# A change to a kernel

A Trainium2 kernel in raw Bass. Each change is traced through the code before it is run; then its result is given, and at the end why.

## The inputs

The reference program's inputs, by name, type and shape:

~~~text
x: float32 [8, 1024, 640]
ctx_2048: float32 [8, 64, 1024]
fside_Bx4x4_0: float32 [8, 4, 4]
L0_xattn_w_q: float32 [640, 640]
L0_xattn_w_k: float32 [1024, 640]
L0_xattn_w_v: float32 [1024, 640]
L0_xattn_w_k_ip: float32 [1024, 640]
L0_xattn_w_v_ip: float32 [1024, 640]
L0_xattn_w_out: float32 [640, 640]
L0_xattn_b_out: float32 [640]
~~~

## The kernel

This version passes the check below. Parts that the changes do not touch are left out, as marked.

~~~python
from contextlib import ExitStack
import concourse.bass as bass
from concourse import mybir
F32 = mybir.dt.float32
F32R = mybir.dt.float32r
ACT = mybir.ActivationFunctionType
ALU = mybir.AluOpType
AX = mybir.AxisListType
P = 128
HEADS, DH = 20, 32
NIP = 8
BOXES = 4
NEG = -10000.0
GRID = 32
GQ = 512
GT = GQ // P
RING = 4
LOADS = 6
def attention_kernel(nc, xT_dram, textT, ipT, bbox, w_q, w_k, w_v, w_k_ip, w_v_ip, w_out, b_out, grid_x, grid_y, outT):
    B, D, S = xT_dram.shape
    C, TT = textT.shape
    TI = ipT.shape[1]
    NTEXT = TT // B
    KEYS = NTEXT + NIP
    KD, KC = D // P, C // P
    GPB = S // GQ
    NG = B * GPB
    TPB = S // P
    HPT = P // DH
    PAIRS = HEADS // 2
    HP = P // 2
    CW = HPT * KEYS
    SW = HEADS * KEYS
    UNITS = GT * SW // 512
    HALF = D // 2
    PB = 2 * NTEXT
    NPB = B // 2
    SCALE = float(DH) ** -0.5
    x_half = xT_dram.rearrange("b (k p) (h q) -> h b p k q", p=P, q=GQ)
    out_half = outT.rearrange("b (m p) (h q) -> h b m p q", p=P, q=GQ)
    k_scratch = nc.dram_tensor("k_scratch", (P, B, KD * KEYS), F32).ap()
    v_scratch = nc.dram_tensor("v_scratch", (B, KEYS, D), F32).ap()
    whole = ExitStack()
    with whole:
        def sb(name, shape, dt=F32, stack=whole):
            return stack.enter_context(nc.sbuf_tensor(name, shape, dt))
        def sem(name):
            return whole.enter_context(nc.semaphore(name))
        bank = [whole.enter_context(nc.psum_tensor(f"bank{i}", [P, 512], F32)) for i in range(8)]
# ... lines 50 to 64 left out
        l_bank = bank[6:8]
        def wait(eng, s, value):
            if not (isinstance(value, int) and value <= 0):
                eng.wait_ge(s, value)
        def three(dst, a_hi, a_lo, b_hi, b_lo, first, last):
            nc.tensor.matmul(dst, a_hi, b_hi, start=first, stop=False)
            nc.tensor.matmul(dst, a_hi, b_lo, start=False, stop=False)
            return nc.tensor.matmul(dst, a_lo, b_hi, start=False, stop=last)
        def x_tile(t, k):
            return t[:, k * GQ:(k + 1) * GQ]
        def x_hi_part(act, g, u, k):
            nc.scalar.activation(x_tile(xT_hi, k), xin[:, u, k, :], ACT.Copy).then_inc(xT_hi_done, 1)
        def x_lo_part(dve, g, u, k):
            dve.wait_ge(xT_hi_done, KD * g + k + 1)
            nc.vector.tensor_tensor(x_tile(xT_lo, k), xin[:, u, k, :], x_tile(xT_hi, k).bitcast(F32), ALU.subtract).then_inc(xT_lo_done, 1)
        def q_steps(pe, g, m, k0=0, k1=KD):
            cols = slice(m * P, (m + 1) * P)
            for k in range(k0, k1):
                if m == 0:
                    pe.wait_ge(xT_lo_done, KD * g + k + 1)
                ins = three(l_bank[(m + 1) % 2][:], wq_hi[:, k, cols], wq_lo[:, k, cols], x_tile(xT_hi, k), x_tile(xT_lo, k), k == 0, k == KD - 1)
            if k1 == KD:
                ins.then_inc(q_ready, 1)
        def q_hi_part(act, g, m):
            act.wait_ge(q_ready, KD * g + m + 1)
            nc.scalar.activation(qT_hi[:, m, :], l_bank[(m + 1) % 2][:], ACT.Copy).then_inc(q_hi_done, 1)
        def q_lo_part(dve, g, m):
            dve.wait_ge(q_hi_done, KD * g + m + 1)
            nc.vector.tensor_tensor(qT_lo[:, m, :], l_bank[(m + 1) % 2][:], qT_hi[:, m, :].bitcast(F32), ALU.subtract).then_inc(q_lo_done, 1)
        def k_head(t, j):
            return t[j * DH:(j + 1) * DH, :, j, :]
        def k_hi_part(act, b):
            act.wait_ge(k_raw_loaded, 16 * (b + 1))
            for j in range(HPT):
                nc.scalar.activation(k_head(k_hi, j), k_raw[j * DH:(j + 1) * DH, :, :], ACT.Copy).then_inc(k_hi_built, 1)
        def k_lo_part(dve, b):
            for j in range(HPT):
                dve.wait_ge(k_hi_built, HPT * b + j + 1)
                nc.vector.tensor_tensor(k_head(k_lo, j), k_raw[j * DH:(j + 1) * DH, :, :], k_head(k_hi, j).bitcast(F32), ALU.subtract).then_inc(k_built, 1)
        def load_k(sp, b):
            sp.dma_start(k_raw[:].rearrange("p m k -> p (m k)"), k_scratch[:, b, :]).then_inc(k_raw_loaded, 16)
        setup = ExitStack()
        with setup:
# ... lines 108 to 124 left out
            def stream(name, k, ring=True):
                ring_place.append(len([r for r in ring_place if r is not None]) if ring else None)
                chunks.append((name, k))
# ... lines 128 to 140 left out
            def slot(name, k):
                return ring_place[chunks.index((name, k))] % RING
# ... lines 143 to 158 left out
            mask_step, v_stored, k_stored = sem("mask_step"), sem("v_stored"), sem("k_stored")
            def wait_lo(eng, name, k):
                c = chunks.index((name, k))
                eng.wait_ge(w_lo_done[c % 2], c // 2 + 1)
            REST = D - 512
            IP_BANKS = ((1, 0, 512), (7, 512, 512 + 2 * REST), (0, 512 + 2 * REST, 2 * D))
            with nc.Block() as block:
                @block.sync
                def _(sp):
                    def load_chunk(c):
                        if c >= LOADS:
                            wait_lo(sp, *chunks[c - LOADS])
                        name, k = chunks[c]
                        sp.dma_start(w_raw[:, c % LOADS, :], weights[name][k * P:(k + 1) * P, :]).then_inc(w_loaded[c % LOADS], 16)
                    for k in range(KC):
                        if k >= RING:
                            sp.wait_ge(ctx_lo_done, k - RING + 1)
                        sp.dma_start(ctx_raw[:, k % RING, 0:TT], textT[k * P:(k + 1) * P, :]).then_inc(ctx_loaded[k % RING], 16)
                        sp.dma_start(ctx_raw[:, k % RING, TT:TT + TI], ipT[k * P:(k + 1) * P, :]).then_inc(ctx_loaded[k % RING], 16)
                        load_chunk(k)
                        if k == RING - 1:
                            sp.dma_start(bias[:], b_out).then_inc(small_loaded, 16)
                            sp.dma_start(boxes[:].rearrange("p n f -> p (n f)"),
                                         bbox.rearrange("(o b) m f -> o (b m f)", o=1).broadcast_to([P, B * BOXES * 4])).then_inc(small_loaded, 16)
                            sp.dma_start(gx[:], grid_x).then_inc(small_loaded, 16)
                            sp.dma_start(gy[:], grid_y).then_inc(small_loaded, 16)
                    for c in range(KC, KC + LOADS + RING - 1):
                        load_chunk(c)
                    v_pairs = v_scratch.rearrange("(i j) k d -> j k i d", j=2)
                    sp.wait_ge(v_text_act, NPB)
                    sp.wait_ge(v_text_dve, NPB)
                    for j in range(2):
                        sp.dma_start(v_pairs[j, 0:NTEXT, :, :], v_text[j * NTEXT:(j + 1) * NTEXT, :, :]).then_inc(v_stored, 16)
                    for c in range(KC + LOADS + RING - 1, len(chunks)):
                        load_chunk(c)
                    sp.wait_ge(k_ipT_act, 1)
                    sp.wait_ge(k_text_act, (KD + 1) // 2)
                    sp.wait_ge(k_text_dve, KD // 2)
                    sp.dma_start(k_scratch.rearrange("p b n -> p (b n)"), k_all[:].rearrange("p b m k -> p (b m k)")).then_inc(k_stored, 16)
                    sp.wait_ge(ip_added, 3)
                    for b in range(B):
                        sp.dma_start(v_scratch[b, NTEXT:KEYS, :], v_ip[b * NIP:(b + 1) * NIP, :]).then_inc(v_stored, 16)
                    sp.wait_ge(k_stored, 16)
                    load_k(sp, 0)
                    sp.wait_ge(v_stored, 16 * (2 + B))
                @block.gpsimd
                def _(pool):
                    nc.gpsimd.memset(ident[:], 0.0).then_inc(ident_zeroed, 1)
                    pool.wait_ge(ident_zeroed, 1)
                    nc.gpsimd.affine_select(out=ident[:], in_=ident[:], compare_op=ALU.not_equal, fill=1.0, base=0,
                                            pattern=[[-1, P]], channel_multiplier=1).then_inc(ident_made, 1)
                    for buf in (k_hi, k_lo):
                        nc.gpsimd.memset(buf[:].rearrange("p m j k -> p (m j k)").bitcast(F32), 0.0).then_inc(k_zeroed, 1)
                    for c in range(1, len(chunks), 2):
                        hi, lo = split_dst(c)
                        pool.wait_ge(w_hi_done, c + 1)
                        nc.gpsimd.tensor_tensor(lo, w_raw[:, c % LOADS, :], hi.bitcast(F32), ALU.subtract).then_inc(w_lo_done[1], 1)
                @block.scalar
                def _(act):
                    def round_chunk(c):
                        act.wait_ge(w_loaded[c % LOADS], 16 * (c // LOADS + 1))
                        r = ring_place[c]
                        if r is not None and r >= RING:
                            r -= RING
                            if r < KC - 1:
                                act.wait_ge(w_used, r + 1)
                            elif r == KC - 1:
                                act.wait_ge(v_text_ready, 2 * NPB)
                            else:
                                k, of_ip = divmod(r - KC, 3)
                                act.wait_ge(w_used, KC - 1 + 3 * k + (3 if of_ip else 1))
                        nc.scalar.activation(split_dst(c)[0], w_raw[:, c % LOADS, :], ACT.Copy).then_inc(w_hi_done, 1)
                    for k in range(KC):
                        act.wait_ge(ctx_loaded[k % RING], 32 * (k // RING + 1))
                        nc.scalar.activation(ctxT_hi[:, k, :], ctx_raw[:, k % RING, 0:TT], ACT.Copy)
                        nc.scalar.activation(ipT_parts[:, k, 0, :], ctx_raw[:, k % RING, TT:TT + TI], ACT.Copy).then_inc(ctx_hi_done, 1)
                        round_chunk(k)
                    for c in range(KC, KC + RING - 1):
                        round_chunk(c)
                    act.dma_start(xin[:, 0, :, :], x_half[0, 0]).then_inc(x_loaded[0], 16)
                    for i in range(NPB):
                        act.wait_ge(v_text_ready, 2 * i + 1)
                        nc.scalar.activation(v_text[:, i, 0:HALF], bank[2 * i][0:PB, 0:HALF], ACT.Copy).then_inc(v_text_act, 1)
                    for c in range(KC + RING - 1, WO0):
                        round_chunk(c)
                        if chunks[c][0] == "q":
                            if chunks[c][1] == 0:
                                act.wait_ge(x_loaded[0], 16)
                            x_hi_part(act, 0, 0, chunks[c][1])
                    for n, (i, c0, c1) in enumerate(IP_BANKS):
                        act.wait_ge(ip_ready, n + 1)
                        nc.scalar.activation(ip_part[:, c0:c1], bank[i][TI:P, 0:c1 - c0], ACT.Copy).then_inc(ip_moved, 1)
                    for m in reversed(range(0, KD, 2)):
                        act.wait_ge(k_text_ready, KD)
                        nc.scalar.activation(k_all[:, :, m, 0:NTEXT], bank[2 + m][:, 0:TT].rearrange("p (b k) -> p b k", b=B),
                                             ACT.Copy, scale=SCALE).then_inc(k_text_act, 1)
                    act.wait_ge(k_ipT_ready, 1)
                    nc.scalar.activation(k_all[:, :, :, NTEXT:KEYS].rearrange("p b m k -> p m b k"),
                                         bank[1][:, 0:KD * TI].rearrange("p (m b k) -> p m b k", b=B, k=NIP), ACT.Copy, scale=SCALE).then_inc(k_ipT_act, 1)
                    act.dma_start(xin[:, 1, :, :], x_half[1, 0]).then_inc(x_loaded[1], 16)
                    for m in range(KD):
                        round_chunk(WO0 + m)
                        if m < KD - 1:
                            q_hi_part(act, 0, m)
                        if m == KD - 3:
                            act.wait_ge(k_zeroed, 2)
                            k_hi_part(act, 0)
                @block.vector
                def _(dve):
                    def lo_chunk(c):
                        if c % 2 == 0:
                            hi, lo = split_dst(c)
                            dve.wait_ge(w_hi_done, c + 1)
                            nc.vector.tensor_tensor(lo, w_raw[:, c % LOADS, :], hi.bitcast(F32), ALU.subtract).then_inc(w_lo_done[0], 1)
                    def make_mask():
                        steps = [0]
                        def step(ins):
                            ins.then_inc(mask_step, 1)
                            steps[0] += 1
                            dve.wait_ge(mask_step, steps[0])
                        def edge(f, cols=None):
                            e = boxes[:, :, f]
                            return e if cols is None else e.unsqueeze(2).broadcast_to([P, B * BOXES, cols])
# ... lines 282 to 297 left out
                    for k in range(KC):
                        dve.wait_ge(ctx_hi_done, k + 1)
                        nc.vector.tensor_tensor(ctxT_lo[:, k, :], ctx_raw[:, k % RING, 0:TT], ctxT_hi[:, k, :].bitcast(F32), ALU.subtract)
                        nc.vector.tensor_tensor(ipT_parts[:, k, 1, :], ctx_raw[:, k % RING, TT:TT + TI], ipT_parts[:, k, 0, :].bitcast(F32), ALU.subtract).then_inc(ctx_lo_done, 1)
                        lo_chunk(k)
                        if k == RING:
# ... lines 304 to 306 left out
                    for i in range(NPB):
                        dve.wait_ge(v_text_ready, 2 * i + 2)
                        nc.vector.tensor_copy(v_text[:, i, HALF:D], bank[2 * i + 1][0:PB, 0:HALF]).then_inc(v_text_dve, 1)
                    for c in range(KC + RING - 1, WO0):
                        lo_chunk(c)
                        if chunks[c][0] == "q":
                            x_lo_part(dve, 0, 0, chunks[c][1])
                    for n, (i, c0, c1) in enumerate(IP_BANKS):
                        dve.wait_ge(ip_moved, n + 1)
                        if i == 7:
                            nc.vector.tensor_tensor(v_ip[:, 512:D], bank[i][0:TI, 0:REST], ip_part[:, c0:c0 + REST], ALU.add)
                            nc.vector.tensor_tensor(k_ip[:, 512:D], bank[i][0:TI, REST:2 * REST], ip_part[:, c0 + REST:c1], ALU.add).then_inc(ip_added, 1)
                        else:
                            nc.vector.tensor_tensor((k_ip if i else v_ip)[:, 0:512], bank[i][0:TI, 0:512], ip_part[:, c0:c1], ALU.add).then_inc(ip_added, 1)
                    for m in range(1, KD, 2):
                        dve.wait_ge(k_text_ready, m + 1)
                        nc.vector.tensor_scalar(k_all[:, :, m, 0:NTEXT], bank[2 + m][:, 0:TT].rearrange("p (b k) -> p b k", b=B),
                                                SCALE, None, ALU.mult).then_inc(k_text_dve, 1)
                    for m in range(KD):
                        lo_chunk(WO0 + m)
# ... lines 327 to 331 left out
                def _(pe):
                    for k in range(KC):
# ... lines 334 to 336 left out
                        for n in range(2 * NPB):
# ... lines 338 to 340 left out
                            if k == KC - 1:
                                ins.then_inc(v_text_ready, 1)
                        if k < KC - 1:
                            ins.then_inc(w_used, 1)
                    def text_keys(k, tiles):
                        wait_lo(pe, "k", k)
                        s = slot("k", k)
                        for m in tiles:
                            if k == 0:
                                pe.wait_ge(v_text_dve if m % 2 else v_text_act, (2 + m) // 2 + 1)
                            rows = slice(m * P, (m + 1) * P)
                            ins = three(bank[2 + m][:, 0:TT], w_hi[:, s, rows], w_lo[:, s, rows], ctxT_hi[:, k, :], ctxT_lo[:, k, :], k == 0, k == KC - 1)
                            if k == KC - 1:
                                ins.then_inc(k_text_ready, 1)
                        if k < KC - 1:
                            ins.then_inc(w_used, 1)
                    def ip_keys_values(k):
                        wait_lo(pe, "v_ip", k)
# ... lines 359 to 361 left out
                        for i, c0, c1 in IP_BANKS:
                            if k == 0:
                                pe.wait_ge(v_text_dve if i % 2 else v_text_act, i // 2 + 1)
                            for part in (w_hi, w_lo):
                                if i == 7:
# ... lines 367 to 371 left out
                            if k == KC - 1:
                                ins.then_inc(ip_ready, 1)
                        if k < KC - 1:
                            ins.then_inc(w_used, 2)
                    for k in range(KC - 1):
                        text_keys(k, range(KD))
# ... lines 378 to 383 left out
                    for m in range(KD):
                        ins = nc.tensor.transpose(bank[1][:, m * TI:(m + 1) * TI], k_ip[:, m * P:(m + 1) * P], ident[0:TI, 0:TI])
                    ins.then_inc(k_ipT_ready, 1)
                    for m in range(KD):
                        if m == 0:
# ... lines 389 to 403 left out
        top, total, inv = sb("top", [P, GT, 2, HEADS]), sb("total", [P, GT, 2, HEADS]), sb("inv", [P, GT, 2, HEADS])
        s_bank, t_bank, v_bank = bank[0:4], bank[2:4], bank[4:6]
        v_raw_loaded, v_zeroed, v_hi_built, v_built = (sem(n) for n in ("v_raw_loaded", "v_zeroed", "v_hi_built", "v_built"))
        score_ready, pT_ready, pv_ready, out_ready = (sem(n) for n in ("score_ready", "pT_ready", "pv_ready", "out_ready"))
        score_copied, exp_done, res_done, pT_hi_done, pv_moved, oT_hi_done = (
            sem(n) for n in ("score_copied", "exp_done", "res_done", "pT_hi_done", "pv_moved", "oT_hi_done"))
        max_done, sum_done, inv_done, pT_lo_done, pv_added, out_done = (
            sem(n) for n in ("max_done", "sum_done", "inv_done", "pT_lo_done", "pv_added", "out_done"))
        mask_added, max_subbed, prob_done, oT_lo_done = (sem(n) for n in ("mask_added", "max_subbed", "prob_done", "oT_lo_done"))
        stored = [sem("stored0"), sem("stored1")]
        def units_for_tile(t):
            return -(-(t + 1) * SW // 512)
        def tile(t):
            return prob[:, t * SW:(t + 1) * SW].rearrange("p (h k) -> p h k", k=KEYS)
        def own_rows(p):
            return (slice(0, HP), slice(HP, P)) if p % 2 == 0 else (slice(HP, P), slice(0, HP))
        def q_ahead(before):
            return 2 if before else KD
        def q_slot(s, before):
            rest = KD - q_ahead(before)
            return [(q_ahead(before) + i // KD, i % KD) for i in range(s * rest, (s + 1) * rest)]
        def q_finished(s, before):
            return [m for m, k in q_slot(s, before) if k == KD - 1]
        def v_head(t, part, j):
            return t[j * HP:(j + 1) * HP, :, part, j * DH:(j + 1) * DH]
        def v_own(j):
            return v_raw[j * HP:(j + 1) * HP, :].rearrange("p (n c) -> p n c", n=PAIRS)[:, :, j * DH:(j + 1) * DH]
        SPANS = ((0, NTEXT), (NTEXT, KEYS))
        with nc.Block() as block:
            @block.sync
            def _(sp):
                def load_v(b):
                    wait(sp, v_built, 2 * b)
                    for h in range(2):
                        sp.dma_start(v_raw[h * KEYS:(h + 1) * KEYS, :], v_scratch[b]).then_inc(v_raw_loaded, 16)
                def group(g, u, b, stores, loads):
                    if loads and u == 0:
                        sp.wait_ge(k_built, HPT * (b + 1))
                        load_k(sp, b + 1)
                    if loads and u == 1:
                        load_v(b + 1)
                    if loads:
                        sp.wait_ge(res_done, KD * (g + 1))
                        sp.wait_ge(xT_lo_done, KD * (g + 1))
                        sp.dma_start(xin[:, u, :, :], x_half[u, b + 1]).then_inc(x_loaded[u], 16)
                    if stores:
                        for m in range(KD):
                            store(g - 1, 1 - u, b if u else b - 1, m)
                def store(g, u, b, m):
                    sp.wait_ge(out_done, KD * g + m + 1)
                    sp.dma_start(out_half[u, b, m], res[:, u, m, :]).then_inc(stored[u], 16)
                load_v(0)
                group(0, 0, 0, False, True)
                group(1, 1, 0, True, True)
                with sp.Fori(1, B - 1) as b:
                    group(2 * b, 0, b, True, True)
                    group(2 * b + 1, 1, b, True, True)
                group(NG - 2, 0, B - 1, True, False)
                group(NG - 1, 1, B - 1, True, False)
                for m in range(KD):
                    store(NG - 1, 1, B - 1, m)
                for u in range(2):
                    sp.wait_ge(stored[u], 16 * KD * NG // 2)
            @block.gpsimd
            def _(pool):
                def add_mask(g, t):
                    pool.wait_ge(score_copied, UNITS * g + units_for_tile(t))
                    ip = tile(t)[:, :, NTEXT:KEYS]
                    m = mask[:, GT * g + t, :].unsqueeze(1).broadcast_to([P, HEADS, NIP])
                    nc.gpsimd.tensor_tensor(ip, ip, m, ALU.add).then_inc(mask_added, 1)
                def sub_max(g, t):
                    pool.wait_ge(max_done, GT * g + t + 1)
                    for n, (k0, k1) in enumerate(SPANS):
                        s = tile(t)[:, :, k0:k1]
                        m = top[:, t, n, :].unsqueeze(2).broadcast_to([P, HEADS, k1 - k0])
                        ins = nc.gpsimd.tensor_tensor(s, s, m, ALU.subtract)
                    ins.then_inc(max_subbed, 1)
                def normalise(g, t):
                    pool.wait_ge(inv_done, GT * g + t + 1)
                    for n, (k0, k1) in enumerate(SPANS):
                        s = tile(t)[:, :, k0:k1]
                        r = inv[:, t, n, :].unsqueeze(2).broadcast_to([P, HEADS, k1 - k0])
                        ins = nc.gpsimd.tensor_tensor(s, s, r, ALU.mult)
                    ins.then_inc(prob_done, 1)
                def oT_part(g, m):
                    pool.wait_ge(oT_hi_done, KD * g + m + 1)
                    nc.gpsimd.tensor_tensor(oT_lo[:, m, :], o_raw[:, m % 2, :], oT_hi[:, m, :].bitcast(F32), ALU.subtract).then_inc(oT_lo_done, 1)
                def group(g, before):
                    add_mask(g, 0)
                    if before:
                        oT_part(g - 1, KD - 1)
                    add_mask(g, 1)
                    add_mask(g, 2)
                    sub_max(g, 0)
                    add_mask(g, 3)
                    for t in range(1, GT):
                        sub_max(g, t)
                    for t in range(GT):
                        normalise(g, t)
                    for m in range(KD - 1):
                        oT_part(g, m)
                nc.gpsimd.memset(v_parts[:].rearrange("p n s c -> p (n s c)").bitcast(F32), 0.0).then_inc(v_zeroed, 1)
                group(0, False)
                group(1, True)
                with pool.Fori(1, B - 1) as b:
                    group(2 * b, True)
                    group(2 * b + 1, True)
                group(NG - 2, True)
                group(NG - 1, True)
                oT_part(NG - 1, KD - 1)
            @block.scalar
            def _(act):
                def copy_scores(g, u):
                    act.wait_ge(score_ready, UNITS * g + u + 1)
                    nc.scalar.activation(prob[:, u * 512:(u + 1) * 512], s_bank[u % 4][:], ACT.Copy).then_inc(score_copied, 1)
                def exponentials(g, t):
                    act.wait_ge(max_subbed, GT * g + t + 1)
                    nc.scalar.activation(prob[:, t * SW:(t + 1) * SW], prob[:, t * SW:(t + 1) * SW], ACT.Exp).then_inc(exp_done, 1)
                def pT_part(g, p):
                    act.wait_ge(pT_ready, PAIRS * g + p + 1)
                    nc.scalar.activation(pT_hi[:, p % 2, :], t_bank[p % 2][:], ACT.Copy).then_inc(pT_hi_done, 1)
                def move_pv(g, p):
                    act.wait_ge(pv_ready, PAIRS * g + p + 1)
                    own, other = own_rows(p)
                    nc.scalar.activation(pv_part[own, :], v_bank[p % 2][other, :], ACT.Copy).then_inc(pv_moved, 1)
                def oT_part(g, m):
                    act.wait_ge(pv_added, PAIRS * g + 2 * m + 2)
                    nc.scalar.activation(oT_hi[:, m, :], o_raw[:, m % 2, :], ACT.Copy).then_inc(oT_hi_done, 1)
                def residual(g, u, b, m):
                    if m == 0:
                        wait(act, x_loaded[u], 16 * (b + 1))
                        wait(act, stored[u], 16 * KD * b)
                    nc.scalar.activation(res[:, u, m, :], xin[:, u, m, :], ACT.Identity, bias=bias[:, m:m + 1]).then_inc(res_done, 1)
                def v_hi_part(b):
                    act.wait_ge(v_zeroed, 1)
                    act.wait_ge(v_raw_loaded, 32 * (b + 1))
                    wait(act, pv_ready, PAIRS * GPB * b)
                    for j in range(2):
                        nc.scalar.activation(v_head(v_parts, 0, j), v_own(j), ACT.Copy).then_inc(v_hi_built, 1)
                def group(g, u, b, before, more):
                    def split_x(k0, k1):
                        if more:
                            if k0 == 0:
                                act.wait_ge(x_loaded[1 - u], 16 * (b + u + 1))
                                act.wait_ge(q_ready, KD * (g + 1))
                            for k in range(k0, k1):
                                x_hi_part(act, g + 1, 1 - u, k)
                    if not before:
                        split_x(0, KD)
                    for n in range(UNITS):
                        copy_scores(g, n)
                        if n == 1 and before:
                            oT_part(g - 1, KD - 1)
                    if before:
                        split_x(0, 3)
                    for t in range(GT):
                        exponentials(g, t)
                        if before and t == 0:
                            split_x(3, KD)
                        if not before and t < 3:
                            q_hi_part(act, g + 1, t)
                    for m in range(KD):
                        residual(g, u, b, m)
                    if u == 0:
                        v_hi_part(b)
                    elif more:
                        act.wait_ge(score_ready, UNITS * (g + 1))
                        k_hi_part(act, b + 1)
                    if more:
                        for m in range(0 if before else 3, q_ahead(before)):
                            q_hi_part(act, g + 1, m)
                    pT_part(g, 0)
                    pT_part(g, 1)
                    for s in range(KD):
                        if s:
                            oT_part(g, s - 1)
                        if more:
                            for m in q_finished(s, before):
                                q_hi_part(act, g + 1, m)
                        for p in (2 * s, 2 * s + 1):
                            move_pv(g, p)
                            if p + 2 < PAIRS:
                                pT_part(g, p + 2)
                q_hi_part(act, 0, KD - 1)
                group(0, 0, 0, False, True)
                group(1, 1, 0, True, True)
                with act.Fori(1, B - 1) as b:
                    group(2 * b, 0, b, True, True)
                    group(2 * b + 1, 1, b, True, True)
                group(NG - 2, 0, B - 1, True, True)
                group(NG - 1, 1, B - 1, True, False)
                oT_part(NG - 1, KD - 1)
            @block.vector
            def _(dve):
                def pT_part(g, p):
                    dve.wait_ge(pT_hi_done, PAIRS * g + p + 1)
                    nc.vector.tensor_tensor(pT_lo[:, p % 2, :], t_bank[p % 2][:], pT_hi[:, p % 2, :].bitcast(F32), ALU.subtract).then_inc(pT_lo_done, 1)
                def add_pv(g, p):
                    m, own = p // 2, own_rows(p)[0]
                    if p % 2 == 0:
                        wait(dve, oT_lo_done, KD * g + max(m - 1, 0))
                    dve.wait_ge(pv_moved, PAIRS * g + p + 1)
                    nc.vector.tensor_tensor(o_raw[own, m % 2, :], v_bank[p % 2][own, :], pv_part[own, :], ALU.add).then_inc(pv_added, 1)
                def maxima(g, t):
                    dve.wait_ge(mask_added, GT * g + t + 1)
                    for n, (k0, k1) in enumerate(SPANS):
                        ins = nc.vector.tensor_reduce(top[:, t, n, :], tile(t)[:, :, k0:k1], AX.X, ALU.max)
                    ins.then_inc(max_done, 1)
                def sums(g, t):
                    dve.wait_ge(exp_done, GT * g + t + 1)
                    for n, (k0, k1) in enumerate(SPANS):
                        nc.vector.tensor_reduce(total[:, t, n, :], tile(t)[:, :, k0:k1], AX.X, ALU.add).then_inc(sum_done, 1)
                    dve.wait_ge(sum_done, 2 * (GT * g + t + 1))
                    nc.vector.reciprocal(inv[:, t, :, :], total[:, t, :, :]).then_inc(inv_done, 1)
                def output(g, u, m):
                    if m == 0:
                        dve.wait_ge(res_done, KD * (g + 1))
                    dve.wait_ge(out_ready, KD * g + m + 1)
                    r = res[:, u, m, :]
                    nc.vector.tensor_tensor(r, l_bank[m % 2][:], r, ALU.add).then_inc(out_done, 1)
                def v_lo_part(b):
                    for j in range(2):
                        dve.wait_ge(v_hi_built, 2 * b + j + 1)
                        nc.vector.tensor_tensor(v_head(v_parts, 1, j), v_own(j), v_head(v_parts, 0, j).bitcast(F32), ALU.subtract).then_inc(v_built, 1)
                def group(g, u, b, before, more):
                    def split_x(k0, k1):
                        if more:
                            for k in range(k0, k1):
                                x_lo_part(dve, g + 1, 1 - u, k)
                    if not before:
                        split_x(0, KD)
                    for t in range(GT):
                        maxima(g, t)
                        if before and t == 2:
                            split_x(0, 2)
                    if before:
                        output(g - 1, 1 - u, 0)
                    else:
                        q_lo_part(dve, g + 1, 0)
                    for t in range(GT):
                        if before and t < 3:
                            split_x(t + 2, t + 3)
                        sums(g, t)
                        if before:
                            output(g - 1, 1 - u, t + 1)
                        elif t == 1 or t == 2:
                            q_lo_part(dve, g + 1, t)
                    if u == 0:
                        v_lo_part(b)
                    elif more:
                        k_lo_part(dve, b + 1)
                    if more:
                        for m in range(0 if before else 3, q_ahead(before)):
                            q_lo_part(dve, g + 1, m)
                    pT_part(g, 0)
                    pT_part(g, 1)
                    for s in range(KD):
                        if more:
                            for m in q_finished(s, before):
                                q_lo_part(dve, g + 1, m)
                        for p in (2 * s, 2 * s + 1):
                            add_pv(g, p)
                            if p + 2 < PAIRS:
                                pT_part(g, p + 2)
                q_lo_part(dve, 0, KD - 1)
                group(0, 0, 0, False, True)
                group(1, 1, 0, True, True)
                with dve.Fori(1, B - 1) as b:
                    group(2 * b, 0, b, True, True)
                    group(2 * b + 1, 1, b, True, True)
                group(NG - 2, 0, B - 1, True, True)
                group(NG - 1, 1, B - 1, True, False)
                for m in range(KD):
                    output(NG - 1, 1, m)
            @block.tensor
            def _(pe):
                def score_unit(g, n, b, new_batch):
                    if n < 2:
                        wait(pe, score_copied, UNITS * g)
                    elif n < 4:
                        wait(pe, pT_lo_done, PAIRS * g)
                    else:
                        pe.wait_ge(score_copied, UNITS * g + n - 3)
                    if n == 0 and new_batch:
                        pe.wait_ge(k_built, HPT * (b + 1))
                    for half in range(2):
                        t, m = divmod(2 * n + half, KD)
                        if t == 0:
                            pe.wait_ge(q_lo_done, KD * g + m + 1)
                        q_cols = slice(t * P, (t + 1) * P)
                        keys = [k[:, m, :, :].rearrange("p j k -> p (j k)") for k in (k_hi, k_lo)]
                        ins = three(s_bank[n % 4][:, half * CW:(half + 1) * CW], qT_hi[:, m, q_cols], qT_lo[:, m, q_cols], *keys, True, True)
                    ins.then_inc(score_ready, 1)
                def p_transpose(g, p):
                    if p < 2:
                        pe.wait_ge(score_copied, UNITS * (g + 1))
                    else:
                        pe.wait_ge(pT_lo_done, PAIRS * g + p - 1)
                    for t in range(GT):
                        if p == 0:
                            pe.wait_ge(prob_done, GT * g + t + 1)
                        src = prob[:, t * SW + p * P:t * SW + (p + 1) * P]
                        ins = nc.tensor.transpose(t_bank[p % 2][:, t * P:(t + 1) * P], src, ident[:])
                    ins.then_inc(pT_ready, 1)
                def pv_pair(g, p, b, new_batch):
                    if p == 0 and new_batch:
                        pe.wait_ge(v_built, 2 * (b + 1))
                    wait(pe, pv_added, PAIRS * g + max(p - 1, 0))
                    pe.wait_ge(pT_lo_done, PAIRS * g + p + 1)
                    v = v_parts[:, p, :, :].rearrange("p s c -> p (s c)")
                    nc.tensor.matmul(v_bank[p % 2][:], v, pT_hi[:, p % 2, :], start=True, stop=False)
                    nc.tensor.matmul(v_bank[p % 2][:], v, pT_lo[:, p % 2, :], start=False, stop=True).then_inc(pv_ready, 1)
                def out_tile(g, m, more=True):
                    if m >= 2:
                        pe.wait_ge(out_done, KD * g + m - 1)
                    elif more:
                        pe.wait_ge(q_lo_done, KD * (g + 2))
                    else:
                        pe.wait_ge(out_done, KD * g)
                    cols = slice(m * P, (m + 1) * P)
                    for k in range(KD):
                        if m == 0:
                            pe.wait_ge(oT_lo_done, KD * g + k + 1)
                        ins = three(l_bank[m % 2][:], wo_hi[:, k, cols], wo_lo[:, k, cols], oT_hi[:, k, :], oT_lo[:, k, :], k == 0, k == KD - 1)
                    ins.then_inc(out_ready, 1)
                def group(g, b, new_batch, before, more):
                    for n in range(UNITS):
                        score_unit(g, n, b, new_batch)
                    if before:
                        for m in range(KD):
                            out_tile(g - 1, m)
                    if more:
                        for m in range(q_ahead(before)):
                            if m < 2:
                                wait(pe, out_done, KD * g - (1 if m == 0 else 0))
                            else:
                                pe.wait_ge(q_lo_done, KD * (g + 1) + m - 1)
                            q_steps(pe, g + 1, m)
                    p_transpose(g, 0)
                    p_transpose(g, 1)
                    for s in range(KD):
                        if more:
                            for m, k in q_slot(s, before):
                                if k == 0:
                                    pe.wait_ge(q_lo_done, KD * (g + 1) + m - 1)
                                q_steps(pe, g + 1, m, k, k + 1)
                        for p in (2 * s, 2 * s + 1):
                            pv_pair(g, p, b, new_batch)
                            if p + 2 < PAIRS:
                                p_transpose(g, p + 2)
                group(0, 0, True, False, True)
                group(1, 0, False, True, True)
                with pe.Fori(1, B - 1) as b:
                    group(2 * b, b, True, True, True)
                    group(2 * b + 1, b, False, True, True)
                group(NG - 2, B - 1, True, True, True)
                group(NG - 1, B - 1, False, True, False)
                for m in range(KD):
                    out_tile(NG - 1, m, more=False)
_WEIGHTS = ["L0_xattn_w_q", "L0_xattn_w_k", "L0_xattn_w_v", "L0_xattn_w_k_ip", "L0_xattn_w_v_ip", "L0_xattn_w_out"]
def kernel(**inputs):
    import numpy as np
    import concourse.bacc as bacc
# ... lines 767 to 784 left out
    for name, a in laid_out.items():
        a = np.ascontiguousarray(a)
        arrays[f"in_{name}"] = a
        args.append(nc.dram_tensor(f"in_{name}", a.shape, mybir.dt.from_np(a.dtype), kind="ExternalInput").ap())
    args.append(nc.dram_tensor("outT", (x.shape[0], x.shape[2], x.shape[1]), F32, kind="ExternalOutput").ap())
# ... lines 790 to 793 left out
~~~

## The check

Each version is built for the chip and then run in the instruction-level simulator with its race detector on. The run must end, and the outputs must be finite and agree with the reference within bounds. A version can fail by a data race, a semaphore race, a deadlock, NaN or inf, wrong values, a read of memory that it has not written, or a refusal by the build. The simulator fills memory that was never written with NaN and refuses most reads of bytes that still belong to an earlier tile.

## Change 1, to the kernel above

~~~diff
--- before.py
+++ after.py
@@ -410,6 +410,7 @@
         max_done, sum_done, inv_done, pT_lo_done, pv_added, out_done = (
             sem(n) for n in ("max_done", "sum_done", "inv_done", "pT_lo_done", "pv_added", "out_done"))
         mask_added, max_subbed, prob_done, oT_lo_done = (sem(n) for n in ("mask_added", "max_subbed", "prob_done", "oT_lo_done"))
+        last_max_subbed, last_prob_done = sem("last_max_subbed"), sem("last_prob_done")
         stored = [sem("stored0"), sem("stored1")]
         def units_for_tile(t):
             return -(-(t + 1) * SW // 512)
@@ -429,6 +430,18 @@
         def v_own(j):
             return v_raw[j * HP:(j + 1) * HP, :].rearrange("p (n c) -> p n c", n=PAIRS)[:, :, j * DH:(j + 1) * DH]
         SPANS = ((0, NTEXT), (NTEXT, KEYS))
+        def turns(shared):
+            return (0, 1, 3, 2) if shared else (0, 1, 2, 3)
+        def subtract_top(eng, t):
+            for n, (k0, k1) in enumerate(SPANS):
+                s = tile(t)[:, :, k0:k1]
+                ins = eng.tensor_tensor(s, s, top[:, t, n, :].unsqueeze(2).broadcast_to([P, HEADS, k1 - k0]), ALU.subtract)
+            return ins
+        def scale_by_inv(eng, t):
+            for n, (k0, k1) in enumerate(SPANS):
+                s = tile(t)[:, :, k0:k1]
+                ins = eng.tensor_tensor(s, s, inv[:, t, n, :].unsqueeze(2).broadcast_to([P, HEADS, k1 - k0]), ALU.mult)
+            return ins
         with nc.Block() as block:
             @block.sync
             def _(sp):
@@ -471,53 +484,49 @@
                     ip = tile(t)[:, :, NTEXT:KEYS]
                     m = mask[:, GT * g + t, :].unsqueeze(1).broadcast_to([P, HEADS, NIP])
                     nc.gpsimd.tensor_tensor(ip, ip, m, ALU.add).then_inc(mask_added, 1)
-                def sub_max(g, t):
+                def sub_max(g, t, count):
                     pool.wait_ge(max_done, GT * g + t + 1)
-                    for n, (k0, k1) in enumerate(SPANS):
-                        s = tile(t)[:, :, k0:k1]
-                        m = top[:, t, n, :].unsqueeze(2).broadcast_to([P, HEADS, k1 - k0])
-                        ins = nc.gpsimd.tensor_tensor(s, s, m, ALU.subtract)
-                    ins.then_inc(max_subbed, 1)
-                def normalise(g, t):
-                    pool.wait_ge(inv_done, GT * g + t + 1)
-                    for n, (k0, k1) in enumerate(SPANS):
-                        s = tile(t)[:, :, k0:k1]
-                        r = inv[:, t, n, :].unsqueeze(2).broadcast_to([P, HEADS, k1 - k0])
-                        ins = nc.gpsimd.tensor_tensor(s, s, r, ALU.mult)
-                    ins.then_inc(prob_done, 1)
+                    subtract_top(nc.gpsimd, t).then_inc(max_subbed, count)
+                def normalise(g, t, shared, count):
+                    pool.wait_ge(inv_done, GT * g + turns(shared).index(t) + 1)
+                    scale_by_inv(nc.gpsimd, t).then_inc(prob_done, count)
                 def oT_part(g, m):
                     pool.wait_ge(oT_hi_done, KD * g + m + 1)
                     nc.gpsimd.tensor_tensor(oT_lo[:, m, :], o_raw[:, m % 2, :], oT_hi[:, m, :].bitcast(F32), ALU.subtract).then_inc(oT_lo_done, 1)
-                def group(g, before):
+                def group(g, before, shared=0):
+                    tiles = [(t, 1) for t in range(GT)] if not shared else [(t, 1 + t // (GT - 2)) for t in range(GT - 1)]
                     add_mask(g, 0)
                     if before:
                         oT_part(g - 1, KD - 1)
                     add_mask(g, 1)
                     add_mask(g, 2)
-                    sub_max(g, 0)
-                    add_mask(g, 3)
-                    for t in range(1, GT):
-                        sub_max(g, t)
-                    for t in range(GT):
-                        normalise(g, t)
+                    for t, count in tiles:
+                        sub_max(g, t, count)
+                        if t == 0:
+                            add_mask(g, 3)
+                    for t, count in tiles:
+                        normalise(g, t, shared, count)
                     for m in range(KD - 1):
                         oT_part(g, m)
                 nc.gpsimd.memset(v_parts[:].rearrange("p n s c -> p (n s c)").bitcast(F32), 0.0).then_inc(v_zeroed, 1)
-                group(0, False)
+                group(0, False, 1)
                 group(1, True)
                 with pool.Fori(1, B - 1) as b:
                     group(2 * b, True)
                     group(2 * b + 1, True)
                 group(NG - 2, True)
-                group(NG - 1, True)
+                group(NG - 1, True, 2)
                 oT_part(NG - 1, KD - 1)
             @block.scalar
             def _(act):
                 def copy_scores(g, u):
                     act.wait_ge(score_ready, UNITS * g + u + 1)
                     nc.scalar.activation(prob[:, u * 512:(u + 1) * 512], s_bank[u % 4][:], ACT.Copy).then_inc(score_copied, 1)
-                def exponentials(g, t):
-                    act.wait_ge(max_subbed, GT * g + t + 1)
+                def exponentials(g, t, shared):
+                    if shared and t == GT - 1:
+                        act.wait_ge(last_max_subbed, shared)
+                    else:
+                        act.wait_ge(max_subbed, GT * g + t + 1)
                     nc.scalar.activation(prob[:, t * SW:(t + 1) * SW], prob[:, t * SW:(t + 1) * SW], ACT.Exp).then_inc(exp_done, 1)
                 def pT_part(g, p):
                     act.wait_ge(pT_ready, PAIRS * g + p + 1)
@@ -540,7 +549,7 @@
                     wait(act, pv_ready, PAIRS * GPB * b)
                     for j in range(2):
                         nc.scalar.activation(v_head(v_parts, 0, j), v_own(j), ACT.Copy).then_inc(v_hi_built, 1)
-                def group(g, u, b, before, more):
+                def group(g, u, b, before, more, shared=0):
                     def split_x(k0, k1):
                         if more:
                             if k0 == 0:
@@ -556,12 +565,12 @@
                             oT_part(g - 1, KD - 1)
                     if before:
                         split_x(0, 3)
-                    for t in range(GT):
-                        exponentials(g, t)
-                        if before and t == 0:
+                    for n, t in enumerate(turns(shared)):
+                        exponentials(g, t, shared)
+                        if before and n == 0:
                             split_x(3, KD)
-                        if not before and t < 3:
-                            q_hi_part(act, g + 1, t)
+                        if not before and n < 3:
+                            q_hi_part(act, g + 1, n)
                     for m in range(KD):
                         residual(g, u, b, m)
                     if u == 0:
@@ -585,13 +594,13 @@
                             if p + 2 < PAIRS:
                                 pT_part(g, p + 2)
                 q_hi_part(act, 0, KD - 1)
-                group(0, 0, 0, False, True)
+                group(0, 0, 0, False, True, 1)
                 group(1, 1, 0, True, True)
                 with act.Fori(1, B - 1) as b:
                     group(2 * b, 0, b, True, True)
                     group(2 * b + 1, 1, b, True, True)
                 group(NG - 2, 0, B - 1, True, True)
-                group(NG - 1, 1, B - 1, True, False)
+                group(NG - 1, 1, B - 1, True, False, 2)
                 oT_part(NG - 1, KD - 1)
             @block.vector
             def _(dve):
@@ -609,11 +618,11 @@
                     for n, (k0, k1) in enumerate(SPANS):
                         ins = nc.vector.tensor_reduce(top[:, t, n, :], tile(t)[:, :, k0:k1], AX.X, ALU.max)
                     ins.then_inc(max_done, 1)
-                def sums(g, t):
-                    dve.wait_ge(exp_done, GT * g + t + 1)
-                    for n, (k0, k1) in enumerate(SPANS):
-                        nc.vector.tensor_reduce(total[:, t, n, :], tile(t)[:, :, k0:k1], AX.X, ALU.add).then_inc(sum_done, 1)
-                    dve.wait_ge(sum_done, 2 * (GT * g + t + 1))
+                def sums(g, t, n):
+                    dve.wait_ge(exp_done, GT * g + n + 1)
+                    for span, (k0, k1) in enumerate(SPANS):
+                        nc.vector.tensor_reduce(total[:, t, span, :], tile(t)[:, :, k0:k1], AX.X, ALU.add).then_inc(sum_done, 1)
+                    dve.wait_ge(sum_done, 2 * (GT * g + n + 1))
                     nc.vector.reciprocal(inv[:, t, :, :], total[:, t, :, :]).then_inc(inv_done, 1)
                 def output(g, u, m):
                     if m == 0:
@@ -625,7 +634,7 @@
                     for j in range(2):
                         dve.wait_ge(v_hi_built, 2 * b + j + 1)
                         nc.vector.tensor_tensor(v_head(v_parts, 1, j), v_own(j), v_head(v_parts, 0, j).bitcast(F32), ALU.subtract).then_inc(v_built, 1)
-                def group(g, u, b, before, more):
+                def group(g, u, b, before, more, shared=0):
                     def split_x(k0, k1):
                         if more:
                             for k in range(k0, k1):
@@ -636,18 +645,24 @@
                         maxima(g, t)
                         if before and t == 2:
                             split_x(0, 2)
+                    if shared:
+                        dve.wait_ge(max_done, GT * (g + 1))
+                        subtract_top(nc.vector, GT - 1).then_inc(last_max_subbed, 1)
                     if before:
                         output(g - 1, 1 - u, 0)
                     else:
                         q_lo_part(dve, g + 1, 0)
-                    for t in range(GT):
-                        if before and t < 3:
-                            split_x(t + 2, t + 3)
-                        sums(g, t)
+                    for n, t in enumerate(turns(shared)):
+                        if before and n < 3:
+                            split_x(n + 2, n + 3)
+                        sums(g, t, n)
+                        if shared and n == 3:
+                            dve.wait_ge(inv_done, GT * (g + 1) - 1)
+                            scale_by_inv(nc.vector, GT - 1).then_inc(last_prob_done, 1)
                         if before:
-                            output(g - 1, 1 - u, t + 1)
-                        elif t == 1 or t == 2:
-                            q_lo_part(dve, g + 1, t)
+                            output(g - 1, 1 - u, n + 1)
+                        elif n == 1 or n == 2:
+                            q_lo_part(dve, g + 1, n)
                     if u == 0:
                         v_lo_part(b)
                     elif more:
@@ -666,13 +681,13 @@
                             if p + 2 < PAIRS:
                                 pT_part(g, p + 2)
                 q_lo_part(dve, 0, KD - 1)
-                group(0, 0, 0, False, True)
+                group(0, 0, 0, False, True, 1)
                 group(1, 1, 0, True, True)
                 with dve.Fori(1, B - 1) as b:
                     group(2 * b, 0, b, True, True)
                     group(2 * b + 1, 1, b, True, True)
                 group(NG - 2, 0, B - 1, True, True)
-                group(NG - 1, 1, B - 1, True, False)
+                group(NG - 1, 1, B - 1, True, False, 2)
                 for m in range(KD):
                     output(NG - 1, 1, m)
             @block.tensor
@@ -694,13 +709,15 @@
                         keys = [k[:, m, :, :].rearrange("p j k -> p (j k)") for k in (k_hi, k_lo)]
                         ins = three(s_bank[n % 4][:, half * CW:(half + 1) * CW], qT_hi[:, m, q_cols], qT_lo[:, m, q_cols], *keys, True, True)
                     ins.then_inc(score_ready, 1)
-                def p_transpose(g, p):
+                def p_transpose(g, p, shared):
                     if p < 2:
                         pe.wait_ge(score_copied, UNITS * (g + 1))
                     else:
                         pe.wait_ge(pT_lo_done, PAIRS * g + p - 1)
                     for t in range(GT):
-                        if p == 0:
+                        if p == 0 and shared and t == GT - 1:
+                            pe.wait_ge(last_prob_done, shared)
+                        elif p == 0:
                             pe.wait_ge(prob_done, GT * g + t + 1)
                         src = prob[:, t * SW + p * P:t * SW + (p + 1) * P]
                         ins = nc.tensor.transpose(t_bank[p % 2][:, t * P:(t + 1) * P], src, ident[:])
@@ -726,7 +743,7 @@
                             pe.wait_ge(oT_lo_done, KD * g + k + 1)
                         ins = three(l_bank[m % 2][:], wo_hi[:, k, cols], wo_lo[:, k, cols], oT_hi[:, k, :], oT_lo[:, k, :], k == 0, k == KD - 1)
                     ins.then_inc(out_ready, 1)
-                def group(g, b, new_batch, before, more):
+                def group(g, b, new_batch, before, more, shared=0):
                     for n in range(UNITS):
                         score_unit(g, n, b, new_batch)
                     if before:
@@ -739,8 +756,8 @@
                             else:
                                 pe.wait_ge(q_lo_done, KD * (g + 1) + m - 1)
                             q_steps(pe, g + 1, m)
-                    p_transpose(g, 0)
-                    p_transpose(g, 1)
+                    p_transpose(g, 0, shared)
+                    p_transpose(g, 1, shared)
                     for s in range(KD):
                         if more:
                             for m, k in q_slot(s, before):
@@ -750,14 +767,14 @@
                         for p in (2 * s, 2 * s + 1):
                             pv_pair(g, p, b, new_batch)
                             if p + 2 < PAIRS:
-                                p_transpose(g, p + 2)
-                group(0, 0, True, False, True)
+                                p_transpose(g, p + 2, shared)
+                group(0, 0, True, False, True, 1)
                 group(1, 0, False, True, True)
                 with pe.Fori(1, B - 1) as b:
                     group(2 * b, b, True, True, True)
                     group(2 * b + 1, b, False, True, True)
                 group(NG - 2, B - 1, True, True, True)
-                group(NG - 1, B - 1, False, True, False)
+                group(NG - 1, B - 1, False, True, False, 2)
                 for m in range(KD):
                     out_tile(NG - 1, m, more=False)
 _WEIGHTS = ["L0_xattn_w_q", "L0_xattn_w_k", "L0_xattn_w_v", "L0_xattn_w_k_ip", "L0_xattn_w_v_ip", "L0_xattn_w_out"]
~~~

### Trace

1. Hunks in order.
 - New semaphores `last_max_subbed` and `last_prob_done`.
 - New helpers `turns`, `subtract_top`, `scale_by_inv`. They touch `prob`, `top` and `inv`.
 - Pool: `sub_max` and `normalise` take a count. A shared group omits tile 3 and increments `max_subbed` and `prob_done` by `count`.
 - Pool calls: group 0 gets shared=1, group NG-1 gets shared=2.
 - Scalar: `exponentials` follows `turns(shared)`. Tile 3 waits on `last_max_subbed`.
 - Vector: `sums(g, t, n)` counts by turn. A shared group adds `subtract_top` and `scale_by_inv` for tile 3.
 - Tensor: `p_transpose` takes `shared`. Tile 3 waits on `last_prob_done`.

2. Shapes. `half * CW` with two halves per 512-column bank gives CW=256, so KEYS=64, NTEXT=56, SW=1280 and UNITS=10. Tile 3 is `prob` columns 3840 to 5119. D=640, so KD=5. Both new vector operations are fp32 `tensor_tensor` on SBUF, with patterns [128, 20, 56] and [128, 20, 8]. Both inputs start at partition 0, so the cross-quadrant hang condition that the Trainium skill gives for VectorE is not met. The scalar operand is a broadcast view with step 0 in the last dimension. The output overlays input 0 exactly, element for element. `tile`, `top` and `inv` are all defined before the helpers are called.

3. Do the Pool counts add up? `1 + t // (GT - 2)` for t=0,1,2 gives 1, 1, 2. In group 0 `max_subbed` goes 1, 2, 4. Group 1 starts at 4 and its tile 0 waits for 5. The last group starts at 4(NG-1) and ends at 4·NG. `prob_done` has the same sums. The register expressions inside `Fori` therefore keep their base of 4g.

4. Can a wait pass early because of the jump? For tile 2 in group 0, `act.wait_ge(max_subbed, GT * g + t + 1)` is 3. The value is 2 after tile 1 and 4 only after tile 2's second subtract. The tensor engine's tile 2 wait, `prob_done >= 3`, likewise opens only on normalise of tile 2. Only Pool increments either semaphore, so no other producer can meet them. An increment of 2 from a compute instruction already appears in `ins.then_inc(w_used, 2)`; here it is on Pool and still one increment at completion.

5. Scalar order in group 0: exp 0, exp 1, exp 3, exp 2, with `q_hi_part` of 0, 1, 2 after the first three turns. `exp_done` becomes 1, 2, 3, 4 for tiles 0, 1, 3, 2. The vector loop uses the same `turns`, and `sums` waits for `GT * g + n + 1`: tile 3 at n=2 waits for 3 and tile 2 at n=3 waits for 4. Each matches its tile. `sum_done` waits are 2, 4, 6, 8 in the issue order of the reduces.

6. Pool's `normalise`: `turns(shared).index(t) + 1` is 1, 2 and 4 for tiles 0, 1, 2. `inv_done` reaches 4 with the reciprocal of tile 2. For shared=0 the index is t, which leaves groups 1 to NG-2 as they were.

7. Added vector subtract. Does it read a finished `top[:, 3]` and finished scores? `dve.wait_ge(max_done, GT * (g + 1))` is 4 in group 0, the increment of tile 3's second reduce. The Trainium skill says a VectorE read after a write on the same engine needs a semaphore, and this wait is one. The first reduce is ahead of the second in a strict FIFO, which that skill states for VectorE; the second's completion therefore stands for both. The scores come from scalar copies and Pool's `add_mask(g, 3)`. `maxima(g, 3)` waited for `mask_added >= 4`, and `add_mask` waited for all 10 units. The wait also closes the overwrite of tile 3 against the two reduces that read it.

8. Does Pool still touch tile 3 at that time? In shared groups its last access to tile 3 is `add_mask(g, 3)`, ordered by step 7. Its concurrent `sub_max` of tiles 0 to 2 ends at column 3839, so there is no overlap. Pool and VectorE may contend for the shared SBUF port, which costs time only.

9. Tile 3 into the exponential. `last_max_subbed` is raised once per shared group on the second subtract. Group 0 waits for 1 and group NG-1 for 2. There are exactly two shared groups, one at each end outside `Fori`, so the value 2 cannot come from an earlier group.

10. Added vector scale at n=3, after `sums(g, 2, 3)`. It waits for `inv_done >= 4g+3`, which is the reciprocal of tile 3 (third turn). The exponential of tile 3 was waited for at n=2 with `exp_done >= 4g+3`. The reduces that read tile 3 were waited for through `sum_done >= 8g+6`. Input, factor and overwrite are all ordered.

11. Tile 3 into the transposes. For p=0 and t=3, `pe.wait_ge(last_prob_done, shared)` is 1 or 2 and is met by the second scale instruction. For p>=1 the same queue has already passed that wait. `prob_done` is no longer needed for tile 3, because Pool does not normalise it here.

12. Overwrites in the next group. In group 1, `copy_scores` writes `prob` after `score_ready`, whose matmuls follow group 0's transposes on the tensor engine, where matmuls complete in program order. Those transposes followed both probability semaphores. For `top[:, 3]` and `inv[:, 3]`, the group 0 readers are on VectorE, and the group 1 writers there follow waits on `mask_added` and `exp_done` that descend from those same scores. For `inv[:, 2]`, Pool's read precedes its own `sub_max(1, 2)`, which group 1's tile 2 exponential awaits.

13. Does group 0 lock up? Vector: maxima 0 to 3, subtract, `q_lo_part(1, 0)`, sums 0, sums 1, q_lo 1, sums 3, q_lo 2, sums 2, scale. Scalar supplies q_hi 0 after exp 0, which needs only Pool's tile 0. Pool's `add_mask(0, 3)` needs all 10 units, which Scalar copies before exp 0, and `sub_max(0)` before it, and that needs the first maximum. Scalar's exp 3 waits for subtract, which needs nothing from exp 3. The tensor engine's projection m=4 waits for `q_lo_done >= 5+3`, met by q_lo 0 to 2 without any transpose. Transposes then wait for the scale, which waits for nothing later on that engine. No cycle.

14. Last group, g=NG-1. Vector issues subtract before `output(g - 1, 1 - u, 0)`. The tensor engine runs `out_tile(g - 1, ...)` ahead of its transposes, and tile m>=2 needs m-1 outputs. Vector gives outputs 0, 1, 2, 3 before the n=3 output; out tile 4 needs three. The scale sits between sums 2 and output 4, waiting only on `inv_done`. Out tile 0 needs `oT_part(g - 1, KD - 1)` on Pool, which still follows `add_mask(g, 0)` only. No cycle.

15. Removed waits: in shared groups Pool's `sub_max` and `normalise` of tile 3 are gone, with their own waits on `max_done` and `inv_done`. Pool's later `oT_part` waits on its own `oT_hi_done`, which descends from `pv_added` and hence from the transposes, so nothing leaned on those waits.

16. Weighing. Counts, order of turns, overwrite hazards and both end groups close. The riskiest new access is VectorE's in-place scale of tile 3, closed by `dve.wait_ge(inv_done, GT * (g + 1) - 1)` before it and `pe.wait_ge(last_prob_done, shared)` after it. Two more semaphores stay small against the 256 on the core, of which some are reserved. The forecast is a pass.

Verdict before the run: it passes the check (chance of passing: 91 in 100).

### Result

The version passed the check.

## Why change 1 passed

A near version deadlocked:

~~~text
DeadlockException: Deadlock detected!
simulate(): machine quiescent with 76 timeline(s) still parked — deadlock:
  core 0 I-1077: parked on SemWait { wait: SyncWait { sync_type: semaphore, id: 147, ant_name: Some("v_built"), wait_mode: sem_ge_imm, wait_value: Some(2), wait_reg: None }, receive_overhead_ns: 0 }
  core 0 I-1285: parked on SemWait { wait: SyncWait { sync_type: semaphore, id: 160, ant_name: Some("inv_done"), wait_mode: sem_ge_imm, wait_value: Some(1), wait_reg: None }, receive_overhead_ns: 35 }
[cut]
~~~

From that version to this one:

~~~diff
--- before.py
+++ after.py
@@ -621,6 +621,6 @@
                 def sums(g, t, n):
                     dve.wait_ge(exp_done, GT * g + n + 1)
-                    for n, (k0, k1) in enumerate(SPANS):
-                        nc.vector.tensor_reduce(total[:, t, n, :], tile(t)[:, :, k0:k1], AX.X, ALU.add).then_inc(sum_done, 1)
+                    for span, (k0, k1) in enumerate(SPANS):
+                        nc.vector.tensor_reduce(total[:, t, span, :], tile(t)[:, :, k0:k1], AX.X, ALU.add).then_inc(sum_done, 1)
                     dve.wait_ge(sum_done, 2 * (GT * g + n + 1))
                     nc.vector.reciprocal(inv[:, t, :, :], total[:, t, :, :]).then_inc(inv_done, 1)
~~~

The change makes the vector engine count its sums by turn, because a shared group takes tiles in the order 0, 1, 3, 2. The place most easily broken is `sums(g, t, n)`. Its parameter `n` must still be the turn number at `dve.wait_ge(sum_done, 2 * (GT * g + n + 1))`. The line `for span, (k0, k1) in enumerate(SPANS):` keeps it so. Turns 0 to 3 of group 0 wait for 2, 4, 6 and 8, and two reduces per turn supply exactly those values.

In the near version the inner loop reused `n`, which Python leaves at 1. Turn 0 of group 0 then waits for 2 * (0 + 1 + 1) = 4, while only 2 increments have been issued. The reciprocal never issues and `inv_done` stays 0. I-1285, parked on `inv_done` at 1, is likely Pool's `normalise` of tile 0. `v_lo_part` comes later on the vector queue, so `v_built` stays 0; I-1077 is likely `load_v(1)` on the sync queue. The printed part of the message names no engine and does not show the wait on `sum_done`.

The kernel before the change also looped over `n`, but its wait used `t`, which protected it. The deciding rule comes from the code: a wait on one's own increments must not exceed those issued before it.

On a chip. No chip run of this version is shown, and a pass in the simulator leaves that open.

The trace in hindsight. Step 5 decided it: "`sum_done` waits are 2, 4, 6, 8 in the issue order of the reduces", which holds only because the inner loop variable is `span`; the step did not say so. The pass agrees with steps 3, 4, 13 and 14 on counts and on the absence of a cycle in both shared groups. No deciding step rested on left-out lines.

To carry over. When a helper gains a counting parameter that a later wait uses, check that no inner loop in the helper rebinds that name, and compute the first trip's wait against the increments issued before it.
